# A change to a kernel

A Trainium2 kernel in raw Bass. Each change is traced through the code before it is run; then its result is given, and at the end why.

## The kernel

This version passes the check below. Parts that the changes do not touch are left out, as marked.

~~~python
from contextlib import ExitStack
import concourse.bass as bass
from concourse import mybir
F32 = mybir.dt.float32
F32R = mybir.dt.float32r
BF16 = mybir.dt.bfloat16
ALU = mybir.AluOpType
ACT = mybir.ActivationFunctionType
AX_X = mybir.AxisListType.X
P = 128
NB, L, D = 8, 256, 256
TOK = NB * L
LT = L // P
DT = D // P
CH = 3 * D // P
FO = 64
HID = 1024
HT = HID // P
HQ, HKV, DH = 16, 4, 16
G = HQ // HKV
QV = HQ * DH + HKV * DH
E, EH, HS = 64, 32, 64
TOPK, CAP = 6, 128
EPT = P // EH
ET = E // EPT
LN_EPS = 1e-5
RMS_EPS = 1.1920929e-07
TWO_PI = 6.283185307179586
TWO_PI_HI = 6.28125
TWO_PI_LO = TWO_PI - TWO_PI_HI
PI_SAFE = 3.1415925
ROUND = 12582912.0
MATS = ["ident", "cos_t", "msin_t", "cos_w", "msin_w", "icos", "imsin", "sumsel", "tri", "ones", "had"]
def mixed_kernel(nc, x, xT, w_in, b_in, short_w, short_b, mlp_w0, mlp_b0, freq, mlp_w1, mlp_b1, mlp_w2, mlp_b2,
                 mlp_w3, filter_bias, w_out, b_out, w1, w3, w2, wqv, wo, wgate, ws_up, ws_down,
                 we_gate, we_val, we_down, mats, decay, pos_emb, expert_sel, out):
    with ExitStack() as ctx:
        def sb(name, shape, dt=F32):
            return ctx.enter_context(nc.sbuf_tensor(name, shape, dt))
        def sem(name):
            return ctx.enter_context(nc.semaphore(name))
        mat = {n: sb("m_" + n, [P, P]) for n in MATS}
        pos_sb = sb("pos_sb", [3, L])
        bin_sb = sb("bin_sb", [P, CH])
        sw = sb("sw", [P, 3, CH])
# ... lines 46 to 50 left out
        m3 = sb("m3", [FO, D])
        mb = sb("mb", [FO, 4])
        fb = sb("fb", [1, D])
        wout = sb("wout", [P, DT, D])
        bout = sb("bout", [P, D])
        wqv_sb = sb("wqv_sb", [P, DT, QV])
        wo_sb = sb("wo_sb", [P, G, D])
        wg_sb = sb("wg_sb", [P, DT, E])
        wsu = sb("wsu", [P, DT, 2 * HS])
        wsd = sb("wsd", [HS, D])
        rms_eps = sb("rms_eps", [P, HQ + HKV])
        mhalf = sb("mhalf", [P, HQ + HKV])
        ln_eps = sb("ln_eps", [P, LT])
        scratch = sb("scratch", [P, 1])
        def views(store, *shapes):
            got, at_word = [], 0
            for shape in shapes:
                n = 1
                for d in shape:
                    n *= d
                piece = store[:, at_word:at_word + n]
                dims = " ".join("abc"[:len(shape)])
                if len(shape) > 1:
                    piece = piece.rearrange(f"p ({dims}) -> p {dims}", **dict(zip("abc", shape)))
                got.append(piece)
                at_word += n
            return got
        store_a = sb("store_a", [P, 2 * DT * E * EH])
        weg, wev = views(store_a, (DT, E * EH), (DT, E * EH))
        win, u, uc, vT, vtok, Vr, Vi, Yr, pr0 = views(
            store_a, (DT, 3 * D), (CH, L + 2), (CH, L), (DT, L), (LT, D), (LT, D), (LT, D), (LT, D), (LT, D))
        store_b = sb("store_b", [P, 2 * DT * HID + HT * D])
        w1_sb, w3_sb, w2_sb = views(store_b, (DT, HID), (DT, HID), (HT, D))
        wed, esel_all = views(store_b, (ET, D), (ET, P))
        esel = esel_all[0:E]
        store_c = sb("store_c", [P, ET * L])
        w2_tmp, _ = views(store_c, (HT, D), (HT, D))
        prob = views(store_c, (HKV, 2 * L), (HKV, 2 * L))
        hT2, = views(store_c, (ET, L))
        xtok = sb("xtok", [P, NB * LT, D])
        xT0 = sb("xT0", [P, DT, TOK])
        x3T = xT0
        gateT = sb("gateT", [E, TOK])
        arg = sb("arg", [FO, L])
        turns = sb("turns", [FO, L])
        hf = sb("hf", [FO, L])
        Kr = sb("Kr", [P, 2, D])
        Ki = sb("Ki", [P, 2, D])
        Yi = sb("Yi", [P, LT, D])
        pr = [pr0] + [sb(f"pr{n}", [P, LT, D]) for n in (1, 2, 3)]
        yx = sb("yx", [P, DT, L])
        lnA, lnA_in = sb("lnA", [P, LT, D]), sb("lnA_in", [P, LT, D])
        x1T = sb("x1T", [P, DT, L])
        th = sb("th", [P, 2, L])
        hT = sb("hT", [P, HT, L])
        lnB, lnB_in = sb("lnB", [P, LT, D]), sb("lnB_in", [P, LT, D])
# ... lines 107 to 113 left out
        QT = sb("QT", [P, HKV, 2, L], F32R)
        KT = sb("KT", [P, HKV, L], F32R)
# ... lines 116 to 119 left out
        lnC, lnC_in = sb("lnC", [P, LT, D]), sb("lnC_in", [P, LT, D])
# ... lines 121 to 125 left out
        top = sb("top", [P, LT, 8])
        tsum = sb("tsum", [P, LT])
        picked = sb("picked", [P, LT, E], BF16)
        before = sb("before", [P, E], BF16)
        onesb = sb("onesb", [P, P], BF16)
        trib = sb("trib", [P, P], BF16)
        wtok = sb("wtok", [P, LT, P])
        stat = {k: sb("stat" + k, [P, LT, 6]) for k in "ABRD"}
        mv = {k: sb("mv" + k, [P, LT, 2]) for k in "ABRD"}
        rstd = {k: sb("rstd" + k, [P, LT]) for k in "ABRD"}
        lnD = lnB
        hs = sb("hs", [HS, L])
        ps = ctx.enter_context(nc.psum_tensor("ps", [P, 8, 512], F32))
        bank = [ps[:, n, :] for n in range(8)]
        s_mat, s_filt, s_wa, s_x, s_xT, s_wb, s_w2l, s_wc, s_wd = (sem("s_" + n) for n in (
            "mat", "filt", "wa", "x", "xT", "wb", "w2l", "wc", "wd"))
        s_out = sem("s_out")
        i_dve, i_pool, i_pe, i_act = (sem("i_" + n) for n in ("dve", "pool", "pe", "act"))
        i_w2 = sem("i_w2")
# ... lines 145 to 150 left out
        names = """a_full a_free a_u a_conv a_vT a_vtok a_Vr a_Yr a_Yi a_yx a_ln a_x1T a_dve a_pool a_var a_rstd a_kept a_Vi a_pool2
                   b_full b_free b_th b_g b_h b_ln b_x2T b_dve b_pool b_var b_rstd b_kept
                   c_qv c_sq c_ms c_rs c_q c_v c_qt c_qtc c_s c_p c_pv c_y c_den c_ssum c_yn c_wo c_ss c_rms c_wod c_tr c_x3
                   c_dve c_pool r_pool r_var r_rstd r_kept r_ln c_lg c_sc c_pick c_pos c_posd c_w c_wtr c_gateT c_before c_cnt c_ql r_dve
                   d_full d_free d_th d_h d_hs d_acc d_accd d_dve d_pool d_var d_rstd d_ln d_act d_g""".split()
        S = {n: sem(n) for n in names}
        class Chain:
            def __init__(self, eng, s, per=None):
                self.eng, self.s, self.per, self.n = eng, s, per, 0
            def begin(self, b):
                if self.n and self.per is None:
                    self.per = self.n
                self.b, self.n = b, 0
            def link(self, ins):
                self.n += 1
                ins.then_inc(self.s, 1)
            def settle(self):
                self.eng.wait_ge(self.s, self.n if self.per is None else self.b * self.per + self.n)
        def at(eng, name, b, k, per):
            eng.wait_ge(S[name], b * per + k)
        def ago(eng, name, b, k, per):
            if not (isinstance(b, int) and b == 0):
                eng.wait_ge(S[name], (b - 1) * per + k)
        def hold():
            nc.vector.memset(scratch[:, :], 0.0)
        def tiles(b):
            return bass.ds(b * LT, LT)
        def toks(b):
            return bass.ds(b * L, L)
        def halves(t):
            return t.rearrange("p (a n) -> p a n", a=2)
        ORDER = """B.up0 R.ln1 A.u0 C.qv R.ln2 B.up1 R.tr A.u1 B.up2 R.logit B.up3 C.q A.u2 B.up4 C.qt A.vT R.route
                   B.up5 A.real B.up6 A.imag B.up7 C.s0 B.down0 C.s1 A.back C.s2 A.out A.ln1 C.s3 C.s4 A.ln2 A.tr
                   C.den B.down1 B.ln1 R.pos C.out C.square B.ln2 B.tr R.weight""".split()
        def layers(eng, steps):
            def turn(a, b, c, r):
                for step in ORDER:
                    n = {"A": a, "B": b, "C": c, "R": r}[step[0]]
                    if n is not None and step in steps:
                        steps[step](n)
            turn(0, None, None, None)
            turn(1, 0, None, None)
            turn(2, 1, 0, None)
            turn(3, 2, 1, 0)
            with eng.Fori(4, NB) as i:
                turn(i, i - 1, i - 2, i - 3)
            turn(None, NB - 1, NB - 2, NB - 3)
            turn(None, None, NB - 1, NB - 2)
            turn(None, None, None, NB - 1)
        def used(eng, name, b, j):
            if j >= 2:
                at(eng, name, b, j - 1, ET + 1)
            else:
                ago(eng, name, b, ET + j, ET + 1)
        def each_batch(eng, step):
            step(0)
            with eng.Fori(1, NB) as b:
                step(b)
        block = ctx.enter_context(nc.Block())
        @block.sync
        def _(sp):
            for n, name in enumerate(MATS):
                sp.dma_start(mat[name][:, :], mats[n]).then_inc(s_mat, 16)
            for dst, src in ((pos_sb[:, :], pos_emb), (m0[:, :], mlp_w0), (m1[:, :], mlp_w1), (m2[:, :], mlp_w2),
                             (m3[:, :], mlp_w3), (mb[:, 0:1], mlp_b0), (mb[:, 1:2], mlp_b1), (mb[:, 2:3], mlp_b2),
                             (mb[:, 3:4], freq), (fb[:, :], filter_bias), (decay_sb[:, :, :], decay)):
                sp.dma_start(dst, src).then_inc(s_filt, 16)
            sp.dma_start(w2_sb[:, :, :], w2).then_inc(s_w2l, 16)
            for dst, src in ((w1_sb, w1), (w3_sb, w3)):
                sp.dma_start(dst[:, :, :], src).then_inc(s_wb, 16)
            for dst, src in ((wqv_sb[:, :, :], wqv), (wo_sb[:, :, :], wo), (wg_sb[:, :, :], wgate)):
                sp.dma_start(dst, src).then_inc(s_wc, 16)
            for dst, src in ((wsu[:, :, :], ws_up), (wsd[:, :], ws_down)):
                sp.dma_start(dst, src).then_inc(s_wd, 16)
            at(sp, "a_full", NB - 1, 9, 9)
            for dst, src in ((weg, we_gate), (wev, we_val)):
                sp.dma_start(dst, src).then_inc(s_wd, 16)
            at(sp, "b_full", NB - 1, 9, 10)
            for dst, src in ((esel, expert_sel), (wed, we_down)):
                sp.dma_start(dst, src).then_inc(s_wd, 16)
            with sp.Fori(0, NB) as b:
                at(sp, "d_ln", b, 2, 2)
                sp.dma_start(out[:, tiles(b), :], lnD[:, :, :]).then_inc(s_out, 16)
            sp.wait_ge(s_out, 16 * NB)
        @block.scalar
        def _(act):
            act.dma_start(xT0[:, :, :], xT).then_inc(s_xT, 16)
            for dst, src in ((win[:, :, :], w_in), (bin_sb[:, :], b_in), (sw[:, :, :], short_w),
                             (sbias[:, :], short_b), (wout[:, :, :], w_out), (bout[:, :], b_out)):
                act.dma_start(dst, src).then_inc(s_wa, 16)
            act.dma_start(xtok[:, :, :], x).then_inc(s_x, 16)
            for k in range(3):
                act.wait_ge(i_dve, 6 * (k + 1))
# ... lines 244 to 255 left out
            def a_vtok(b):
                at(act, "a_full", b, 4, 9)
                nc.scalar.activation(vtok[:, :, :], halves(bank[0]), ACT.Copy).then_inc(S["a_vtok"], 1)
# ... lines 259 to 268 left out
            def b_th(b, h):
                at(act, "b_full", b, h + 1, 10)
                if h >= 2:
                    at(act, "b_g", b, h - 1, 8)
                else:
                    ago(act, "b_g", b, h + 7, 8)
                nc.scalar.activation(th[:, h % 2, :], bank[1 + h % 2][:, 0:L], ACT.Tanh, scale=0.5)\
                    .then_inc(S["b_th"], 1)
# ... lines 277 to 302 left out
            def c_exp(b, n):
                at(act, "c_s", b, n + 1, 4)
                if n >= 2:
                    at(act, "c_pv", b, n - 1, 4)
                else:
                    ago(act, "c_pv", b, n + 3, 4)
                for h in range(0, HKV, 2):
                    last = nc.scalar.activation(prob[n % 2][:, h:h + 2, :], ps[:, 3 + h:5 + h, :], ACT.Exp)
                last.then_inc(S["c_p"], 1)
# ... lines 312 to 327 left out
            def c_gateT(b):
                at(act, "c_wtr", b, 1, 1)
                nc.scalar.activation(gateT[:, toks(b)], bank[7][0:E, 0:L], ACT.Copy).then_inc(S["c_gateT"], 1)
            layers(act, {"A.u0": lambda b: a_u(b, 0), "A.u1": lambda b: a_u(b, 1), "A.u2": lambda b: a_u(b, 2),
                         "A.vT": a_vtok, "A.real": lambda b: a_spec(b, 0), "A.imag": lambda b: a_spec(b, 1),
                         "A.tr": a_x1T, "B.tr": b_x2T, "C.qv": c_sq, "C.qt": c_qtc, "C.square": c_ss,
                         "R.tr": c_x3, "R.logit": c_sc, "R.weight": c_gateT,
                         **{f"B.up{h}": lambda b, h=h: b_th(b, h) for h in range(HT)},
                         **{f"C.s{n}": lambda b, n=n: c_exp(b, n) for n in range(4)}})
            at(act, "b_g", NB - 1, 8, 8)
            def d_gates(b):
                for j in range(ET + 1):
                    at(act, "d_full", b, j + 1, ET + 1)
                    used(act, "d_g", b, j)
                    n = P if j < ET else HS
                    nc.scalar.activation(th[0:n, j % 2, :], bank[2 * (j % 2)][0:n, 0:L], ACT.Tanh, scale=0.5)\
                        .then_inc(S["d_th"], 1)
            each_batch(act, d_gates)
        @block.tensor
        def _(pe):
            mm, tr = nc.tensor.matmul, nc.tensor.transpose
            ident = mat["ident"]
            pe.wait_ge(s_mat, 16 * len(MATS))
            pe.wait_ge(s_filt, 16 * 11)
            mm(bank[0][0:FO, 0:L], m0[:, :], pos_sb[:, :], start=True, stop=True).then_inc(i_pe, 1)
            pe.wait_ge(i_act, 1)
# ... lines 354 to 426 left out
            def b_up(b, h):
                if h == 0:
                    at(pe, "a_x1T", b, 1, 1)
                if h >= 2:
                    at(pe, "b_h", b, h - 1, 8)
                elif h == 0:
                    ago(pe, "b_free", b, 1, 1)
                else:
                    ago(pe, "b_x2T", b, 1, 1)
                for q, w in enumerate((w1_sb, w3_sb)):
                    for c in range(DT):
                        last = mm(halves(bank[1 + h % 2])[:, q, :], w[:, c, h * P:(h + 1) * P], x1T[:, c, :],
                                  start=c == 0, stop=c == DT - 1)
                last.then_inc(S["b_full"], 1)
# ... lines 441 to 539 left out
            def s_then_pv(n):
                def step(b):
                    if n < 4:
                        c_s(b, n)
                    if n:
                        c_pv(b, n - 1)
                return step
# ... lines 547 to 551 left out
                        "R.tr": c_tr, "R.logit": c_lg, "R.pos": c_pos, "R.weight": c_wtr,
                        **{f"B.up{h}": lambda b, h=h: b_up(b, h) for h in range(HT)},
                        **{f"C.s{n}": s_then_pv(n) for n in range(5)}})
            pe.wait_ge(s_wd, 16 * 6)
            at(pe, "c_gateT", NB - 1, 1, 1)
            at(pe, "c_wod", NB - 1, 1, 1)
            def down(b, j):
                at(pe, "d_h", b, j + 1, ET + 1)
                if j == 0:
                    ago(pe, "d_accd", b, 1, 1)
                for t in range(LT):
                    h = hT2[:, j, t * P:(t + 1) * P] if j < ET else hs[:, t * P:(t + 1) * P]
                    w = wed[:, j, :] if j < ET else wsd[:, :]
                    last = mm(bank[4 + t][:, 0:D], h, w, start=j == 0, stop=j == ET)
                if j == ET:
                    last.then_inc(S["d_acc"], 1)
            def d_experts(b):
                for j in range(ET + 1):
                    if j >= 2:
                        down(b, j - 2)
                    else:
                        used(pe, "d_h", b, j)
                    o = halves(bank[2 * (j % 2)])
                    if j < ET:
                        for q, w in enumerate((weg, wev)):
                            for c in range(DT):
                                mm(o[:, q, :], w[:, c, j * P:(j + 1) * P], x3T[:, c, toks(b)],
                                   start=c == 0, stop=c == DT - 1)
                        last = mm(bank[1 + 2 * (j % 2)][:, 0:L], esel[:, j, :], gateT[:, toks(b)],
                                  start=True, stop=True)
                    else:
                        for q in range(2):
                            for c in range(DT):
                                last = mm(o[0:HS, q, :], wsu[:, c, (1 - q) * HS:(2 - q) * HS], x3T[:, c, toks(b)],
                                          start=c == 0, stop=c == DT - 1)
                    last.then_inc(S["d_full"], 1)
                down(b, ET - 1)
                down(b, ET)
            each_batch(pe, d_experts)
        @block.vector
        def _(dve):
            V = nc.vector
            setup = Chain(dve, i_dve)
            setup.begin(0)
            dve.wait_ge(s_filt, 16 * 11)
            for k in range(3):
                dve.wait_ge(i_pe, k + 1)
# ... lines 599 to 701 left out
            def b_h(b, h):
                ch = chains["B"]
                if h == 0:
                    ch.begin(b)
                    ago(dve, "b_full", b, 9, 10)
                at(dve, "b_th", b, h + 1, 8)
                o = halves(bank[1 + h % 2])
                V.scalar_tensor_tensor(out=hT[:, h, :], in0=th[:, h % 2, :], scalar=1.0, in1=o[:, 0, :],
                                       op0=ALU.add, op1=ALU.mult).then_inc(S["b_g"], 1)
                at(dve, "b_g", b, h + 1, 8)
                V.tensor_tensor(hT[:, h, :], hT[:, h, :], o[:, 1, :], ALU.mult).then_inc(S["b_h"], 1)
# ... lines 713 to 760 left out
            def c_y(b, p):
                at(dve, "c_pv", b, 2 * p + 2, 4)
                if p == 0:
                    ago(dve, "c_wo", b, 1, 1)
                V.tensor_copy(yT[:, 2 * p:2 * p + 2, :], halves(bank[7])).then_inc(S["c_y"], 1)
# ... lines 766 to 836 left out
                         "C.s4": lambda b: c_y(b, 1), "C.den": c_yn, "C.square": c_ln,
                         "R.ln1": r_ln, "R.ln2": r_ln2, "R.route": c_route, "R.pos": c_w,
                         **{f"B.up{h}": lambda b, h=h: b_h(b, h) for h in range(HT)}})
            at(dve, "r_kept", NB - 1, 1, 1)
            def d_hidden(b):
                for j in range(ET + 1):
                    at(dve, "d_th", b, j + 1, ET + 1)
                    n = P if j < ET else HS
                    o = halves(bank[2 * (j % 2)])
                    h = hT2[:, j, :] if j < ET else hs[:, :]
                    if j == 0:
                        ago(dve, "d_acc", b, 1, 1)
                    V.scalar_tensor_tensor(out=h, in0=th[0:n, j % 2, :], scalar=1.0, in1=o[0:n, 0, :],
                                           op0=ALU.add, op1=ALU.mult).then_inc(S["d_g"], 1)
                    at(dve, "d_g", b, j + 1, ET + 1)
                    if j < ET:
                        V.tensor_tensor(h, h, o[:, 1, :], ALU.mult).then_inc(S["d_dve"], 1)
                        at(dve, "d_dve", b, j + 1, ET + LT)
                        V.tensor_tensor(h, h, bank[1 + 2 * (j % 2)][:, 0:L], ALU.mult).then_inc(S["d_h"], 1)
                    else:
                        V.scalar_tensor_tensor(out=h, in0=h, scalar=0.5, in1=o[0:HS, 1, :],
                                               op0=ALU.mult, op1=ALU.mult).then_inc(S["d_h"], 1)
                at(dve, "d_acc", b, 1, 1)
                for t in range(LT):
                    last = V.tensor_tensor(lnC_in[:, t, :], bank[4 + t][:, 0:D],
                                           xtok[:, bass.ds(b * LT + t, 1), :].rearrange("p o d -> p (o d)"), ALU.add)
                last.then_inc(S["d_accd"], 1)
                at(dve, "d_accd", b, 1, 1)
                for t in range(LT):
                    V.bn_stats(stat["D"][:, t, :], lnC_in[:, t, :]).then_inc(S["d_dve"], 1)
                at(dve, "d_dve", b, ET + LT, ET + LT)
                hold()
                for t in range(LT):
                    last = V.bn_aggr(mv["D"][:, t, :], stat["D"][:, t, :])
                last.then_inc(S["d_var"], 1)
                at(dve, "d_var", b, 1, 1)
                at(dve, "d_rstd", b, 1, 1)
                if not (isinstance(b, int) and b == 0):
                    dve.wait_ge(s_out, 16 * b)
                for t in range(LT):
                    V.tensor_scalar(lnD[:, t, :], lnC_in[:, t, :], mv["D"][:, t, 0:1], rstd["D"][:, t:t + 1],
                                    ALU.subtract, ALU.mult).then_inc(S["d_ln"], 1)
            each_batch(dve, d_hidden)
        @block.gpsimd
        def _(pool):
            Gp = nc.gpsimd
            pool.wait_ge(s_mat, 16 * len(MATS))
            Gp.tensor_copy(onesb[:, :], mat["ones"][:, :])
            Gp.tensor_copy(trib[:, :], mat["tri"][:, :])
# ... lines 886 to 911 left out
            def rstd_of(key, b):
                k = key.lower()
                at(pool, k + "_var", b, 1, 1)
                ago(pool, k + "_ln", b, 2, 2)
                Gp.tensor_tensor(out=rstd[key][:, :], in0=mv[key][:, :, 1], in1=ln_eps[:, :], op=ALU.add)\
                    .then_inc(S[k + "_pool"], 1)
                at(pool, k + "_pool", b, 1, 1)
                Gp.tensor_tensor(out=rstd[key][:, :], in0=rstd[key][:, :], in1=mhalf[:, 0:LT], op=ALU.pow)\
                    .then_inc(S[k + "_rstd"], 1)
# ... lines 921 to 944 left out
            def a_rows(b):
                keep("A", b, lnA)
            def b_rows(b):
                keep("B", b, lnB)
# ... lines 949 to 965 left out
            def r_rows(b):
                keep("R", b, lnC)
            def c_before(b):
# ... lines 969 to 972 left out
                Gp.tensor_tensor(out=before[:, :], in0=before[:, :], in1=picked[:, 1, :], op=ALU.add)\
                    .then_inc(S["c_before"], 1)
            layers(pool, {"A.imag": a_Yi, "A.ln1": lambda b: rstd_of("A", b), "A.ln2": a_rows,
                          "B.ln1": lambda b: rstd_of("B", b), "B.ln2": b_rows, "C.qv": c_rs, "C.square": c_rows,
                          "R.ln1": lambda b: rstd_of("R", b), "R.ln2": r_rows, "R.pos": c_before})
            def d_power(b):
                at(pool, "d_var", b, 1, 1)
                ago(pool, "d_ln", b, 2, 2)
                Gp.tensor_tensor(out=rstd["D"][:, :], in0=mv["D"][:, :, 1], in1=ln_eps[:, :], op=ALU.add)\
                    .then_inc(S["d_pool"], 1)
                at(pool, "d_pool", b, 1, 1)
                Gp.tensor_tensor(out=rstd["D"][:, :], in0=rstd["D"][:, :], in1=mhalf[:, 0:LT], op=ALU.pow)\
                    .then_inc(S["d_rstd"], 1)
            each_batch(pool, d_power)
def kernel(**inputs):
    import math
    import numpy as np
# ... lines 990 to 992 left out
    v = {n: np.asarray(a) for n, a in inputs.items()}
    def rows(a):
        return a.reshape(-1, P, a.shape[-1]).transpose(1, 0, 2)
    wo = v["L1_attn_Wo"].reshape(HKV, 2, 2, DH, D).transpose(0, 3, 2, 1, 4).reshape(HKV, DH, G, D)
    wo_pad = np.zeros((HKV, 32, G, D), wo.dtype)
    wo_pad[:, :DH] = wo
    up = v["L1_ffn_w_up"].transpose(1, 0, 2)
    x = v["L0_attn_x"].reshape(TOK, D)
    laid = {
        "x": rows(x), "xT": rows(x.T),
# ... lines 1003 to 1010 left out
        "w1": rows(v["L0_ffn_W1"].T), "w3": rows(v["L0_ffn_W3"].T), "w2": rows(v["L0_ffn_W2"].T),
        "wqv": rows(np.concatenate([v["L1_attn_Wq"], v["L1_attn_Wv"]], axis=1)),
        "wo": wo_pad.reshape(P, G, D), "wgate": rows(v["L1_ffn_w_gate"]),
        "ws_up": rows(v["L1_ffn_w_shared_up"]), "ws_down": v["L1_ffn_w_shared_down"],
        "we_gate": rows(up[:, :, :EH].reshape(D, E * EH)), "we_val": rows(up[:, :, EH:].reshape(D, E * EH)),
        "we_down": rows(v["L1_ffn_w_down"].reshape(E * EH, D)),
    }
    t, k = np.arange(P, dtype=np.float64), np.arange(P, dtype=np.float64) + 0.5
    angle = 2 * np.pi / L * t[:, None] * k[None, :]
# ... lines 1020 to 1034 left out
    laid["mats"] = np.stack([square[m] for m in MATS]).astype(np.float32)
    laid["pos_emb"] = np.stack([pos, np.cos(ang), -np.sin(ang)]).astype(np.float32)
    laid["decay"] = rows(np.exp(-pos[:, None] * deltas[None, :]).astype(np.float32))
    e = np.arange(E)[:, None, None]
    laid["expert_sel"] = (e == EPT * np.arange(ET)[None, :, None] + n[None, None, :] // EH).astype(np.float32)
    order = ["x", "xT", "w_in", "b_in", "short_w", "short_b", "mlp_w0", "mlp_b0", "freq", "mlp_w1", "mlp_b1",
             "mlp_w2", "mlp_b2", "mlp_w3", "filter_bias", "w_out", "b_out", "w1", "w3", "w2", "wqv", "wo", "wgate",
             "ws_up", "ws_down", "we_gate", "we_val", "we_down", "mats", "decay", "pos_emb", "expert_sel"]
    arrays, args = {}, []
    for name in order:
        a = np.ascontiguousarray(laid[name])
        arrays["in_" + name] = a
        args.append(nc.dram_tensor("in_" + name, a.shape, mybir.dt.from_np(a.dtype), kind="ExternalInput").ap())
    out = nc.dram_tensor("out_0", (TOK, D), F32, kind="ExternalOutput").ap()
# ... lines 1049 to 1052 left out
~~~

## The check

Each version is built for the chip and then run in the instruction-level simulator with its race detector on. The run must end, and the outputs must be finite and agree with the reference within bounds. A version can fail by a data race, a semaphore race, a deadlock, NaN or inf, wrong values, a read of memory that it has not written, or a refusal by the build. The simulator fills memory that was never written with NaN and refuses most reads of bytes that still belong to an earlier tile.

## Change 1, to the kernel above

~~~diff
--- before.py
+++ after.py
@@ -30,15 +30,42 @@
 TWO_PI_LO = TWO_PI - TWO_PI_HI
 PI_SAFE = 3.1415925
 ROUND = 12582912.0
+EW = 3 * D + P
+STAGES = 8
+SLOTS = 5
 MATS = ["ident", "cos_t", "msin_t", "cos_w", "msin_w", "icos", "imsin", "sumsel", "tri", "ones", "had"]
 def mixed_kernel(nc, x, xT, w_in, b_in, short_w, short_b, mlp_w0, mlp_b0, freq, mlp_w1, mlp_b1, mlp_w2, mlp_b2,
-                 mlp_w3, filter_bias, w_out, b_out, w1, w3, w2, wqv, wo, wgate, ws_up, ws_down,
-                 we_gate, we_val, we_down, mats, decay, pos_emb, expert_sel, out):
+                 mlp_w3, filter_bias, w_out, b_out, w1, w3, w2, wqv, wo, wgate,
+                 mats, decay, pos_emb, wexp, out):
     with ExitStack() as ctx:
+        layers_memory = ExitStack()
         def sb(name, shape, dt=F32):
+            return layers_memory.enter_context(nc.sbuf_tensor(name, shape, dt))
+        def keep_sb(name, shape, dt=F32):
             return ctx.enter_context(nc.sbuf_tensor(name, shape, dt))
         def sem(name):
             return ctx.enter_context(nc.semaphore(name))
+        xtok = keep_sb("xtok", [P, NB * LT, D])
+        xT0 = keep_sb("xT0", [P, DT, TOK])
+        x3T = xT0
+        gateT = keep_sb("gateT", [E, TOK])
+        mhalf = keep_sb("mhalf", [P, HQ + HKV])
+        ln_eps = keep_sb("ln_eps", [P, LT])
+        scratch = keep_sb("scratch", [P, 1])
+        stat = {k: keep_sb("stat" + k, [P, LT, 6]) for k in "ABRD"}
+        mv = {k: keep_sb("mv" + k, [P, LT, 2]) for k in "ABRD"}
+        rstd = {k: keep_sb("rstd" + k, [P, LT]) for k in "ABRD"}
+        win = sb("win", [P, DT, 3 * D])
+        u = sb("u", [P, CH, L + 2])
+        uc = sb("uc", [P, CH, L])
+        vT = sb("vT", [P, DT, L])
+        vtok, Vr, Vi, Yr, Yi = (sb(n, [P, LT, D]) for n in ("vtok", "Vr", "Vi", "Yr", "Yi"))
+        pr = [sb(f"pr{n}", [P, LT, D]) for n in range(4)]
+        Kr = sb("Kr", [P, 2, D])
+        Ki = sb("Ki", [P, 2, D])
+        yx = sb("yx", [P, DT, L])
+        lnA, lnA_in = sb("lnA", [P, LT, D]), sb("lnA_in", [P, LT, D])
+        wout = sb("wout", [P, DT, D])
         mat = {n: sb("m_" + n, [P, P]) for n in MATS}
         pos_sb = sb("pos_sb", [3, L])
         bin_sb = sb("bin_sb", [P, CH])
@@ -51,17 +78,11 @@
         m3 = sb("m3", [FO, D])
         mb = sb("mb", [FO, 4])
         fb = sb("fb", [1, D])
-        wout = sb("wout", [P, DT, D])
         bout = sb("bout", [P, D])
         wqv_sb = sb("wqv_sb", [P, DT, QV])
         wo_sb = sb("wo_sb", [P, G, D])
         wg_sb = sb("wg_sb", [P, DT, E])
-        wsu = sb("wsu", [P, DT, 2 * HS])
-        wsd = sb("wsd", [HS, D])
         rms_eps = sb("rms_eps", [P, HQ + HKV])
-        mhalf = sb("mhalf", [P, HQ + HKV])
-        ln_eps = sb("ln_eps", [P, LT])
-        scratch = sb("scratch", [P, 1])
         def views(store, *shapes):
             got, at_word = [], 0
             for shape in shapes:
@@ -75,31 +96,13 @@
                 got.append(piece)
                 at_word += n
             return got
-        store_a = sb("store_a", [P, 2 * DT * E * EH])
-        weg, wev = views(store_a, (DT, E * EH), (DT, E * EH))
-        win, u, uc, vT, vtok, Vr, Vi, Yr, pr0 = views(
-            store_a, (DT, 3 * D), (CH, L + 2), (CH, L), (DT, L), (LT, D), (LT, D), (LT, D), (LT, D), (LT, D))
-        store_b = sb("store_b", [P, 2 * DT * HID + HT * D])
-        w1_sb, w3_sb, w2_sb = views(store_b, (DT, HID), (DT, HID), (HT, D))
-        wed, esel_all = views(store_b, (ET, D), (ET, P))
-        esel = esel_all[0:E]
-        store_c = sb("store_c", [P, ET * L])
+        w1_sb, w3_sb, w2_sb = sb("w1_sb", [P, DT, HID]), sb("w3_sb", [P, DT, HID]), sb("w2_sb", [P, HT, D])
+        store_c = sb("store_c", [P, 2 * HT * D])
         w2_tmp, _ = views(store_c, (HT, D), (HT, D))
         prob = views(store_c, (HKV, 2 * L), (HKV, 2 * L))
-        hT2, = views(store_c, (ET, L))
-        xtok = sb("xtok", [P, NB * LT, D])
-        xT0 = sb("xT0", [P, DT, TOK])
-        x3T = xT0
-        gateT = sb("gateT", [E, TOK])
         arg = sb("arg", [FO, L])
         turns = sb("turns", [FO, L])
         hf = sb("hf", [FO, L])
-        Kr = sb("Kr", [P, 2, D])
-        Ki = sb("Ki", [P, 2, D])
-        Yi = sb("Yi", [P, LT, D])
-        pr = [pr0] + [sb(f"pr{n}", [P, LT, D]) for n in (1, 2, 3)]
-        yx = sb("yx", [P, DT, L])
-        lnA, lnA_in = sb("lnA", [P, LT, D]), sb("lnA_in", [P, LT, D])
         x1T = sb("x1T", [P, DT, L])
         th = sb("th", [P, 2, L])
         hT = sb("hT", [P, HT, L])
@@ -130,15 +133,24 @@
         onesb = sb("onesb", [P, P], BF16)
         trib = sb("trib", [P, P], BF16)
         wtok = sb("wtok", [P, LT, P])
-        stat = {k: sb("stat" + k, [P, LT, 6]) for k in "ABRD"}
-        mv = {k: sb("mv" + k, [P, LT, 2]) for k in "ABRD"}
-        rstd = {k: sb("rstd" + k, [P, LT]) for k in "ABRD"}
-        lnD = lnB
-        hs = sb("hs", [HS, L])
+        layers_memory.close()
+        def d_sb(name, shape, dt=F32):
+            return keep_sb("mix_" + name, shape, dt)
+        stage = d_sb("stage", [P, STAGES, EW])
+        whi = d_sb("whi", [P, ET + 1, EW], F32R)
+        wlo = d_sb("wlo", [P, ET + 1, 3 * D], F32R)
+        xhi = d_sb("xhi", [P, DT, L], F32R)
+        xlo = d_sb("xlo", [P, DT, L], F32R)
+        ghl = d_sb("ghl", [P, L], F32R)
+        dth = d_sb("dth", [P, SLOTS, L])
+        dh = d_sb("dh", [P, SLOTS, L])
+        hhi = d_sb("hhi", [P, SLOTS, L], F32R)
+        hlo = d_sb("hlo", [P, SLOTS, L], F32R)
+        lnD, lnD_in = d_sb("lnD", [P, LT, D]), d_sb("lnD_in", [P, LT, D])
         ps = ctx.enter_context(nc.psum_tensor("ps", [P, 8, 512], F32))
         bank = [ps[:, n, :] for n in range(8)]
-        s_mat, s_filt, s_wa, s_x, s_xT, s_wb, s_w2l, s_wc, s_wd = (sem("s_" + n) for n in (
-            "mat", "filt", "wa", "x", "xT", "wb", "w2l", "wc", "wd"))
+        s_mat, s_filt, s_wa, s_x, s_xT, s_wb, s_w2l, s_wc, s_we = (sem("s_" + n) for n in (
+            "mat", "filt", "wa", "x", "xT", "wb", "w2l", "wc", "we"))
         s_out = sem("s_out")
         i_dve, i_pool, i_pe, i_act = (sem("i_" + n) for n in ("dve", "pool", "pe", "act"))
         i_w2 = sem("i_w2")
@@ -152,7 +164,7 @@
                    b_full b_free b_th b_g b_h b_ln b_x2T b_dve b_pool b_var b_rstd b_kept
                    c_qv c_sq c_ms c_rs c_q c_v c_qt c_qtc c_s c_p c_pv c_y c_den c_ssum c_yn c_wo c_ss c_rms c_wod c_tr c_x3
                    c_dve c_pool r_pool r_var r_rstd r_kept r_ln c_lg c_sc c_pick c_pos c_posd c_w c_wtr c_gateT c_before c_cnt c_ql r_dve
-                   d_full d_free d_th d_h d_hs d_acc d_accd d_dve d_pool d_var d_rstd d_ln d_act d_g""".split()
+                   d_full d_th d_g d_dve d_h d_hh d_hl d_down d_xh d_x d_wh d_w d_accd d_pool d_var d_rstd d_ln d_stat""".split()
         S = {n: sem(n) for n in names}
         class Chain:
             def __init__(self, eng, s, per=None):
@@ -197,15 +209,27 @@
             turn(None, NB - 1, NB - 2, NB - 3)
             turn(None, None, NB - 1, NB - 2)
             turn(None, None, None, NB - 1)
-        def used(eng, name, b, j):
-            if j >= 2:
-                at(eng, name, b, j - 1, ET + 1)
-            else:
-                ago(eng, name, b, ET + j, ET + 1)
+        TILES = ET + 1
+        def slot(j):
+            return j % (SLOTS - 1) if j < ET else SLOTS - 1
+        def layers_through(eng):
+            at(eng, "c_gateT", NB - 1, 1, 1)
+            at(eng, "c_w", NB - 1, 1, 1)
+            at(eng, "r_kept", NB - 1, 1, 1)
+            at(eng, "c_before", NB - 1, 1, 1)
         def each_batch(eng, step):
             step(0)
             with eng.Fori(1, NB) as b:
                 step(b)
+        def first(b):
+            return isinstance(b, int) and b == 0
+        def h_free(eng, b, j):
+            if j == ET:
+                ago(eng, "d_down", b, TILES, TILES)
+            elif j < SLOTS - 1:
+                ago(eng, "d_down", b, j + ET - SLOTS + 2, TILES)
+            else:
+                at(eng, "d_down", b, j - SLOTS + 2, TILES)
         block = ctx.enter_context(nc.Block())
         @block.sync
         def _(sp):
@@ -220,18 +244,16 @@
                 sp.dma_start(dst[:, :, :], src).then_inc(s_wb, 16)
             for dst, src in ((wqv_sb[:, :, :], wqv), (wo_sb[:, :, :], wo), (wg_sb[:, :, :], wgate)):
                 sp.dma_start(dst, src).then_inc(s_wc, 16)
-            for dst, src in ((wsu[:, :, :], ws_up), (wsd[:, :], ws_down)):
-                sp.dma_start(dst, src).then_inc(s_wd, 16)
             at(sp, "a_full", NB - 1, 9, 9)
-            for dst, src in ((weg, we_gate), (wev, we_val)):
-                sp.dma_start(dst, src).then_inc(s_wd, 16)
-            at(sp, "b_full", NB - 1, 9, 10)
-            for dst, src in ((esel, expert_sel), (wed, we_down)):
-                sp.dma_start(dst, src).then_inc(s_wd, 16)
+            at(sp, "a_kept", NB - 1, 1, 1)
+            for j in range(TILES):
+                if j >= STAGES:
+                    sp.wait_ge(S["d_w"], j - STAGES + 1)
+                sp.dma_start(stage[:, j % STAGES, :], wexp[j]).then_inc(s_we, 16)
             with sp.Fori(0, NB) as b:
                 at(sp, "d_ln", b, 2, 2)
                 sp.dma_start(out[:, tiles(b), :], lnD[:, :, :]).then_inc(s_out, 16)
-            sp.wait_ge(s_out, 16 * NB)
+            sp.wait_ge(s_out, 16 * (NB + 1))
         @block.scalar
         def _(act):
             act.dma_start(xT0[:, :, :], xT).then_inc(s_xT, 16)
@@ -334,15 +356,49 @@
                          "R.tr": c_x3, "R.logit": c_sc, "R.weight": c_gateT,
                          **{f"B.up{h}": lambda b, h=h: b_th(b, h) for h in range(HT)},
                          **{f"C.s{n}": lambda b, n=n: c_exp(b, n) for n in range(4)}})
-            at(act, "b_g", NB - 1, 8, 8)
-            def d_gates(b):
-                for j in range(ET + 1):
-                    at(act, "d_full", b, j + 1, ET + 1)
-                    used(act, "d_g", b, j)
-                    n = P if j < ET else HS
-                    nc.scalar.activation(th[0:n, j % 2, :], bank[2 * (j % 2)][0:n, 0:L], ACT.Tanh, scale=0.5)\
-                        .then_inc(S["d_th"], 1)
-            each_batch(act, d_gates)
+            layers_through(act)
+            def d_split_w(j):
+                act.wait_ge(s_we, 16 * (j + 1))
+                nc.scalar.activation(whi[:, j, :], stage[:, j % STAGES, :], ACT.Copy).then_inc(S["d_wh"], 1)
+            def d_xhi(b):
+                if not first(b):
+                    at(act, "d_full", b - 1, TILES, TILES)
+                nc.scalar.activation(ghl[0:E, :], gateT[:, toks(b)], ACT.Copy)
+                nc.scalar.activation(xhi[:, :, :], x3T[:, :, toks(b)], ACT.Copy).then_inc(S["d_xh"], 1)
+            def d_tanh(b, j):
+                at(act, "d_full", b, j + 1, TILES)
+                if j < SLOTS - 1 or j == ET:
+                    ago(act, "d_g", b, j + ET - SLOTS + 2 if j < ET else TILES, TILES)
+                else:
+                    at(act, "d_g", b, j - SLOTS + 2, TILES)
+                g = halves(bank[2 * (j % 2)] if j < ET else bank[7])[:, 0, :]
+                nc.scalar.activation(dth[:, slot(j), :], g, ACT.Tanh, scale=0.5).then_inc(S["d_th"], 1)
+            def d_hhi(b, j):
+                at(act, "d_h", b, j + 1, TILES)
+                h_free(act, b, j)
+                nc.scalar.activation(hhi[:, slot(j), :], dh[:, slot(j), :], ACT.Copy).then_inc(S["d_hh"], 1)
+            def d_act(b):
+                if first(b):
+                    d_split_w(0)
+                d_xhi(b)
+                if first(b):
+                    d_split_w(1)
+                    d_split_w(2)
+                else:
+                    d_tanh(b - 1, ET)
+                    d_hhi(b - 1, ET - 1)
+                for j in range(ET):
+                    d_tanh(b, j)
+                    if j:
+                        d_hhi(b, j - 1)
+                    elif not first(b):
+                        d_hhi(b - 1, ET)
+                    if first(b) and j + 3 < TILES:
+                        d_split_w(j + 3)
+            each_batch(act, d_act)
+            d_tanh(NB - 1, ET)
+            d_hhi(NB - 1, ET - 1)
+            d_hhi(NB - 1, ET)
         @block.tensor
         def _(pe):
             mm, tr = nc.tensor.matmul, nc.tensor.transpose
@@ -552,42 +608,53 @@
                         "R.tr": c_tr, "R.logit": c_lg, "R.pos": c_pos, "R.weight": c_wtr,
                         **{f"B.up{h}": lambda b, h=h: b_up(b, h) for h in range(HT)},
                         **{f"C.s{n}": s_then_pv(n) for n in range(5)}})
-            pe.wait_ge(s_wd, 16 * 6)
-            at(pe, "c_gateT", NB - 1, 1, 1)
-            at(pe, "c_wod", NB - 1, 1, 1)
+            layers_through(pe)
+            def up(b, j):
+                if first(b):
+                    pe.wait_ge(S["d_w"], j + 1)
+                if j == 0:
+                    at(pe, "d_x", b, 1, 1)
+                if j == ET:
+                    ago(pe, "d_h", b, TILES, TILES)
+                elif j >= 2:
+                    at(pe, "d_h", b, j - 1, TILES)
+                else:
+                    ago(pe, "d_h", b, ET - 1 + j, TILES)
+                o = halves(bank[2 * (j % 2)] if j < ET else bank[7])
+                for q in range(2):
+                    for c in range(DT):
+                        cols = slice(q * D + c * P, q * D + (c + 1) * P)
+                        for n, (w, v) in enumerate(((wlo, xhi), (whi, xhi), (whi, xlo))):
+                            last = mm(o[:, q, :], w[:, j, cols], v[:, c, :], start=c + n == 0,
+                                      stop=c == DT - 1 and n == 2)
+                if j < ET:
+                    last = mm(bank[1 + 2 * (j % 2)][:, 0:L], whi[:, j, 3 * D:EW], ghl[:, :], start=True, stop=True)
+                last.then_inc(S["d_full"], 1)
             def down(b, j):
-                at(pe, "d_h", b, j + 1, ET + 1)
+                at(pe, "d_hh", b, j + 1, TILES)
+                at(pe, "d_hl", b, j + 1, TILES)
                 if j == 0:
                     ago(pe, "d_accd", b, 1, 1)
                 for t in range(LT):
-                    h = hT2[:, j, t * P:(t + 1) * P] if j < ET else hs[:, t * P:(t + 1) * P]
-                    w = wed[:, j, :] if j < ET else wsd[:, :]
-                    last = mm(bank[4 + t][:, 0:D], h, w, start=j == 0, stop=j == ET)
-                if j == ET:
-                    last.then_inc(S["d_acc"], 1)
-            def d_experts(b):
-                for j in range(ET + 1):
-                    if j >= 2:
-                        down(b, j - 2)
-                    else:
-                        used(pe, "d_h", b, j)
-                    o = halves(bank[2 * (j % 2)])
-                    if j < ET:
-                        for q, w in enumerate((weg, wev)):
-                            for c in range(DT):
-                                mm(o[:, q, :], w[:, c, j * P:(j + 1) * P], x3T[:, c, toks(b)],
-                                   start=c == 0, stop=c == DT - 1)
-                        last = mm(bank[1 + 2 * (j % 2)][:, 0:L], esel[:, j, :], gateT[:, toks(b)],
-                                  start=True, stop=True)
-                    else:
-                        for q in range(2):
-                            for c in range(DT):
-                                last = mm(o[0:HS, q, :], wsu[:, c, (1 - q) * HS:(2 - q) * HS], x3T[:, c, toks(b)],
-                                          start=c == 0, stop=c == DT - 1)
-                    last.then_inc(S["d_full"], 1)
-                down(b, ET - 1)
-                down(b, ET)
-            each_batch(pe, d_experts)
+                    rows = slice(t * P, (t + 1) * P)
+                    for n, (h, w) in enumerate(((hhi, whi), (hhi, wlo), (hlo, whi))):
+                        last = mm(bank[4 + t][:, 0:D], h[:, slot(j), rows], w[:, j, 2 * D:3 * D],
+                                  start=j + n == 0, stop=j == ET and n == 2)
+                last.then_inc(S["d_down"], 1)
+            def d_pe(b):
+                if not first(b):
+                    down(b - 1, ET - 3)
+                    down(b - 1, ET - 2)
+                for j in range(ET):
+                    if j >= 3:
+                        down(b, j - 3)
+                    elif j and not first(b):
+                        down(b - 1, ET - 2 + j)
+                    up(b, j)
+                up(b, ET)
+            each_batch(pe, d_pe)
+            for j in range(ET - 3, TILES):
+                down(NB - 1, j)
         @block.vector
         def _(dve):
             V = nc.vector
@@ -837,46 +904,88 @@
                          "C.s4": lambda b: c_y(b, 1), "C.den": c_yn, "C.square": c_ln,
                          "R.ln1": r_ln, "R.ln2": r_ln2, "R.route": c_route, "R.pos": c_w,
                          **{f"B.up{h}": lambda b, h=h: b_h(b, h) for h in range(HT)}})
-            at(dve, "r_kept", NB - 1, 1, 1)
-            def d_hidden(b):
-                for j in range(ET + 1):
-                    at(dve, "d_th", b, j + 1, ET + 1)
-                    n = P if j < ET else HS
-                    o = halves(bank[2 * (j % 2)])
-                    h = hT2[:, j, :] if j < ET else hs[:, :]
-                    if j == 0:
-                        ago(dve, "d_acc", b, 1, 1)
-                    V.scalar_tensor_tensor(out=h, in0=th[0:n, j % 2, :], scalar=1.0, in1=o[0:n, 0, :],
-                                           op0=ALU.add, op1=ALU.mult).then_inc(S["d_g"], 1)
-                    at(dve, "d_g", b, j + 1, ET + 1)
-                    if j < ET:
-                        V.tensor_tensor(h, h, o[:, 1, :], ALU.mult).then_inc(S["d_dve"], 1)
-                        at(dve, "d_dve", b, j + 1, ET + LT)
-                        V.tensor_tensor(h, h, bank[1 + 2 * (j % 2)][:, 0:L], ALU.mult).then_inc(S["d_h"], 1)
-                    else:
-                        V.scalar_tensor_tensor(out=h, in0=h, scalar=0.5, in1=o[0:HS, 1, :],
-                                               op0=ALU.mult, op1=ALU.mult).then_inc(S["d_h"], 1)
-                at(dve, "d_acc", b, 1, 1)
-                for t in range(LT):
-                    last = V.tensor_tensor(lnC_in[:, t, :], bank[4 + t][:, 0:D],
+            layers_through(dve)
+            V.memset(scratch[:, :], 0.0).then_inc(s_out, 16)
+            def d_rest_w(j):
+                dve.wait_ge(S["d_wh"], j + 1)
+                V.tensor_tensor(wlo[:, j, :], stage[:, j % STAGES, 0:3 * D], whi[:, j, 0:3 * D].bitcast(F32),
+                                ALU.subtract).then_inc(S["d_w"], 1)
+            def d_xlo(b):
+                at(dve, "d_xh", b, 1, 1)
+                V.tensor_tensor(ghl[E:P, :], gateT[:, toks(b)], ghl[0:E, :].bitcast(F32), ALU.subtract)
+                V.tensor_tensor(xlo[:, :, :], x3T[:, :, toks(b)], xhi[:, :, :].bitcast(F32), ALU.subtract)\
+                    .then_inc(S["d_x"], 1)
+            def d_hidden(b, j):
+                at(dve, "d_th", b, j + 1, TILES)
+                if j == ET:
+                    ago(dve, "d_hl", b, TILES, TILES)
+                    ago(dve, "d_hh", b, TILES, TILES)
+                elif j < SLOTS - 1:
+                    ago(dve, "d_hl", b, j + ET - SLOTS + 2, TILES)
+                    ago(dve, "d_hh", b, j + ET - SLOTS + 2, TILES)
+                else:
+                    at(dve, "d_hl", b, j - SLOTS + 2, TILES)
+                    at(dve, "d_hh", b, j - SLOTS + 2, TILES)
+                o = halves(bank[2 * (j % 2)] if j < ET else bank[7])
+                h = dh[:, slot(j), :]
+                V.scalar_tensor_tensor(out=h, in0=dth[:, slot(j), :], scalar=1.0, in1=o[:, 0, :],
+                                       op0=ALU.add, op1=ALU.mult).then_inc(S["d_g"], 1)
+                at(dve, "d_g", b, j + 1, TILES)
+                if j < ET:
+                    V.tensor_tensor(h, h, o[:, 1, :], ALU.mult).then_inc(S["d_dve"], 1)
+                    at(dve, "d_dve", b, j + 1, ET)
+                    V.tensor_tensor(h, h, bank[1 + 2 * (j % 2)][:, 0:L], ALU.mult).then_inc(S["d_h"], 1)
+                else:
+                    V.scalar_tensor_tensor(out=h, in0=h, scalar=0.5, in1=o[:, 1, :],
+                                           op0=ALU.mult, op1=ALU.mult).then_inc(S["d_h"], 1)
+            def d_sum(b):
+                at(dve, "d_down", b, TILES, TILES)
+                for t in range(LT):
+                    last = V.tensor_tensor(lnD_in[:, t, :], bank[4 + t][:, 0:D],
                                            xtok[:, bass.ds(b * LT + t, 1), :].rearrange("p o d -> p (o d)"), ALU.add)
                 last.then_inc(S["d_accd"], 1)
+            def d_stats(b):
                 at(dve, "d_accd", b, 1, 1)
                 for t in range(LT):
-                    V.bn_stats(stat["D"][:, t, :], lnC_in[:, t, :]).then_inc(S["d_dve"], 1)
-                at(dve, "d_dve", b, ET + LT, ET + LT)
+                    last = V.bn_stats(stat["D"][:, t, :], lnD_in[:, t, :])
+                last.then_inc(S["d_stat"], 1)
+                at(dve, "d_stat", b, 1, 1)
                 hold()
                 for t in range(LT):
                     last = V.bn_aggr(mv["D"][:, t, :], stat["D"][:, t, :])
                 last.then_inc(S["d_var"], 1)
+            def d_norm(b):
                 at(dve, "d_var", b, 1, 1)
                 at(dve, "d_rstd", b, 1, 1)
-                if not (isinstance(b, int) and b == 0):
-                    dve.wait_ge(s_out, 16 * b)
-                for t in range(LT):
-                    V.tensor_scalar(lnD[:, t, :], lnC_in[:, t, :], mv["D"][:, t, 0:1], rstd["D"][:, t:t + 1],
+                dve.wait_ge(s_out, 16 * (b + 1))
+                for t in range(LT):
+                    V.tensor_scalar(lnD[:, t, :], lnD_in[:, t, :], mv["D"][:, t, 0:1], rstd["D"][:, t:t + 1],
                                     ALU.subtract, ALU.mult).then_inc(S["d_ln"], 1)
-            each_batch(dve, d_hidden)
+            def d_dve(b):
+                if first(b):
+                    d_rest_w(0)
+                d_xlo(b)
+                if first(b):
+                    d_rest_w(1)
+                    d_rest_w(2)
+                else:
+                    d_hidden(b - 1, ET)
+                for j in range(ET):
+                    d_hidden(b, j)
+                    if first(b) and j + 3 < TILES:
+                        d_rest_w(j + 3)
+                    if not first(b):
+                        if j == 1:
+                            d_sum(b - 1)
+                        elif j == 2:
+                            d_stats(b - 1)
+                        elif j == 4:
+                            d_norm(b - 1)
+            each_batch(dve, d_dve)
+            d_hidden(NB - 1, ET)
+            d_sum(NB - 1)
+            d_stats(NB - 1)
+            d_norm(NB - 1)
         @block.gpsimd
         def _(pool):
             Gp = nc.gpsimd
@@ -975,15 +1084,28 @@
             layers(pool, {"A.imag": a_Yi, "A.ln1": lambda b: rstd_of("A", b), "A.ln2": a_rows,
                           "B.ln1": lambda b: rstd_of("B", b), "B.ln2": b_rows, "C.qv": c_rs, "C.square": c_rows,
                           "R.ln1": lambda b: rstd_of("R", b), "R.ln2": r_rows, "R.pos": c_before})
+            layers_through(pool)
+            def d_hlo(b, j):
+                at(pool, "d_hh", b, j + 1, TILES)
+                Gp.tensor_tensor(out=hlo[:, slot(j), :], in0=dh[:, slot(j), :], in1=hhi[:, slot(j), :].bitcast(F32),
+                                 op=ALU.subtract).then_inc(S["d_hl"], 1)
             def d_power(b):
                 at(pool, "d_var", b, 1, 1)
-                ago(pool, "d_ln", b, 2, 2)
                 Gp.tensor_tensor(out=rstd["D"][:, :], in0=mv["D"][:, :, 1], in1=ln_eps[:, :], op=ALU.add)\
                     .then_inc(S["d_pool"], 1)
                 at(pool, "d_pool", b, 1, 1)
                 Gp.tensor_tensor(out=rstd["D"][:, :], in0=rstd["D"][:, :], in1=mhalf[:, 0:LT], op=ALU.pow)\
                     .then_inc(S["d_rstd"], 1)
-            each_batch(pool, d_power)
+            def d_pool(b):
+                if not first(b):
+                    d_hlo(b - 1, ET)
+                for j in range(ET):
+                    d_hlo(b, j)
+                    if j == 2 and not first(b):
+                        d_power(b - 1)
+            each_batch(pool, d_pool)
+            d_hlo(NB - 1, ET)
+            d_power(NB - 1)
 def kernel(**inputs):
     import math
     import numpy as np
@@ -996,7 +1118,19 @@
     wo = v["L1_attn_Wo"].reshape(HKV, 2, 2, DH, D).transpose(0, 3, 2, 1, 4).reshape(HKV, DH, G, D)
     wo_pad = np.zeros((HKV, 32, G, D), wo.dtype)
     wo_pad[:, :DH] = wo
-    up = v["L1_ffn_w_up"].transpose(1, 0, 2)
+    up = v["L1_ffn_w_up"]
+    n = np.arange(P)
+    wexp = np.zeros((ET + 1, P, EW), up.dtype)
+    for q, part in enumerate((up[:, :, :EH], up[:, :, EH:])):
+        a = part.reshape(ET, EPT, DT, P, EH).transpose(0, 3, 2, 1, 4)
+        wexp[:ET, :, q * D:(q + 1) * D] = a.reshape(ET, P, D)
+    wexp[:ET, :, 2 * D:3 * D] = v["L1_ffn_w_down"].reshape(ET, P, D)
+    wexp[:ET, :, 3 * D:] = n[None, :, None] % E == EPT * np.arange(ET)[:, None, None] + n[None, None, :] // EH
+    shared = v["L1_ffn_w_shared_up"].reshape(DT, P, 2, HS)
+    for q in range(2):
+        for c in range(DT):
+            wexp[ET, :, q * D + c * P:q * D + c * P + HS] = shared[c, :, 1 - q]
+    wexp[ET, :HS, 2 * D:3 * D] = v["L1_ffn_w_shared_down"]
     x = v["L0_attn_x"].reshape(TOK, D)
     laid = {
         "x": rows(x), "xT": rows(x.T),
@@ -1011,9 +1145,7 @@
         "w1": rows(v["L0_ffn_W1"].T), "w3": rows(v["L0_ffn_W3"].T), "w2": rows(v["L0_ffn_W2"].T),
         "wqv": rows(np.concatenate([v["L1_attn_Wq"], v["L1_attn_Wv"]], axis=1)),
         "wo": wo_pad.reshape(P, G, D), "wgate": rows(v["L1_ffn_w_gate"]),
-        "ws_up": rows(v["L1_ffn_w_shared_up"]), "ws_down": v["L1_ffn_w_shared_down"],
-        "we_gate": rows(up[:, :, :EH].reshape(D, E * EH)), "we_val": rows(up[:, :, EH:].reshape(D, E * EH)),
-        "we_down": rows(v["L1_ffn_w_down"].reshape(E * EH, D)),
+        "wexp": wexp,
     }
     t, k = np.arange(P, dtype=np.float64), np.arange(P, dtype=np.float64) + 0.5
     angle = 2 * np.pi / L * t[:, None] * k[None, :]
@@ -1035,11 +1167,9 @@
     laid["mats"] = np.stack([square[m] for m in MATS]).astype(np.float32)
     laid["pos_emb"] = np.stack([pos, np.cos(ang), -np.sin(ang)]).astype(np.float32)
     laid["decay"] = rows(np.exp(-pos[:, None] * deltas[None, :]).astype(np.float32))
-    e = np.arange(E)[:, None, None]
-    laid["expert_sel"] = (e == EPT * np.arange(ET)[None, :, None] + n[None, None, :] // EH).astype(np.float32)
     order = ["x", "xT", "w_in", "b_in", "short_w", "short_b", "mlp_w0", "mlp_b0", "freq", "mlp_w1", "mlp_b1",
              "mlp_w2", "mlp_b2", "mlp_w3", "filter_bias", "w_out", "b_out", "w1", "w3", "w2", "wqv", "wo", "wgate",
-             "ws_up", "ws_down", "we_gate", "we_val", "we_down", "mats", "decay", "pos_emb", "expert_sel"]
+             "mats", "decay", "pos_emb", "wexp"]
     arrays, args = {}, []
     for name in order:
         a = np.ascontiguousarray(laid[name])
~~~

### Trace

1. Hunks in the diff's order.
 - Constants: EW = 3·256+128 = 896, STAGES 8, SLOTS 5. The arguments for the expert weights become one `wexp`.
 - Memory: `sb` goes into `layers_memory`, while `keep_sb` holds xtok, xT0, gateT, mhalf, ln_eps, scratch, stat, mv and rstd. The A buffers become separate tensors, and store_a, store_b, wsu, wsd and hs go.
 - After `layers_memory.close()`, stage, whi, wlo, xhi, xlo, ghl, dth, dh, hhi, hlo, lnD and lnD_in reuse the bytes.
 - Semaphores: s_wd becomes s_we, and the d_ names change.
 - Helpers: slot, layers_through, first, h_free.
 - SP: 17 loads into 8 stage slots on s_we; the final s_out wait grows by 16.
 - ScalarE: weight split, xhi and ghl, tanh, hhi.
 - TensorE: three-product up into banks 0-3 and 7, down into banks 4 and 5.
 - VectorE: s_out seed, wlo, xlo, hidden, sum, stats, norm.
 - GpSimd: hlo and power.
 - Host: wexp layout and argument order.

2. Space, in bytes per partition. Kept: xtok 16384, xT0 16384, gateT 8192, mhalf 80, ln_eps 8, scratch 4, stat 192, mv 64, rstd 32, together 41340. Second phase: stage 28672, whi 17·896·4 = 60928, wlo 17·768·4 = 52224, xhi and xlo 4096, ghl 1024, dth, dh, hhi and hlo 20480, lnD and lnD_in 4096, together 171520. The total is 212860, against about 208 KiB = 212992 usable in the Trainium skill's SBUF page. It fits by 132 bytes unpadded. Rounding each small tensor up to 32 bytes would give 213152, which is too much. The raw allocator's rounding is not printed, so a refusal stays possible but unproved.

3. Does stage overwrite live layer data? Layer memory begins with win 6144, u 6192, uc 6144, vT 2048 (20528), then vtok, Vr, Vi and Yr, reaching 28720. Stage's 28672 bytes end inside Yr. SP waits on `a_full` at 9 of the last batch and on `a_kept`. The A steps themselves are partly left out; on the printed names these buffers all feed the A output that these two waits follow. Everything beyond stage is written only after `layers_through`, which waits for the last c_gateT, c_w, r_kept and c_before, the closing R work of ScalarE, VectorE and GpSimd. TensorE's c_wtr precedes c_gateT.

4. Stage reuse. Load j ≥ 8 waits `S["d_w"], j - STAGES + 1`: j=8 waits 1, j=16 waits 9. VectorE's d_rest_w(0) reads stage slot 0 and waits d_wh, so ScalarE's read is done too. The WAR side is ordered.

5. Stage RAW side. SP issues `dma_start(stage[:, j % STAGES, :], wexp[j]).then_inc(s_we, 16)` for j=0..7 with no wait between them. ScalarE runs `act.wait_ge(s_we, 16 * (j + 1))`, so it waits 16 for tile 0, 32 for tile 1 and 48 for tile 2. Does 16 prove that tile 0 landed? Each load is 128 partitions and runs on 16 engines, each posting +1 on its own. The Trainium skill's DMA page says that with two DMAs in flight on one semaphore a wait for 16·(k+1) can pass before DMA k has landed, because a later DMA's early engine completions fill the count. Being on one SP queue does not order completion between engines. For example, engines 0-14 may give tile 0 fifteen increments, and engine 0's increment for tile 1 makes 16 while engine 15 still owes tile 0. The wait has several possible sets of increments that meet it.

6. Is some other line able to order tile 0's load before its read? d_split_w(0) waits only s_we before reading `stage[:, 0, :]`. layers_through names layer semaphores only, and SP does not wait between loads. Later trips have the same shape: at tile 8, slots 1..7 may still be in flight. The printed load semaphores of the earlier version are grouped, w2 having its own s_w2l, and the old expert loads were awaited by TensorE as the total `s_wd, 16 * 6`, which no partial set can meet. Here the waits are partial counts with eight loads outstanding. Nothing closes it.

7. s_out also mixes sources: `V.memset(scratch...).then_inc(s_out, 16)` and the output DMA. d_norm(0) waits 16, which only the memset can supply, since DMA 0 needs d_ln = 2 after that norm. d_norm(1) waits 32, the memset plus DMA 0, and DMA 1 is not yet issued. The end wait 144 is 16·9. This one is ordered.

8. Slots. For j<4, the former user of slot j is j+12 of the previous batch, count j+13, and j+ET-SLOTS+2 = j+13. For 4≤j<16 it is j-4, count j-3. dth waits d_g, dh waits d_hl and d_hh, and hhi waits d_down; hlo follows d_hh and inherits that wait. `ago(b-1, TILES)` at b=1 gives (1-2)·17+17 = 0, which is harmless.

9. Banks. up(b,2) on banks 0 and 1 waits d_h for tile 0, after tanh and all VectorE reads. up(1,0) waits 15, tile 14's last read; up(1,1) waits 16. Bank 7 waits the previous TILES. down(b,0) waits d_accd. The two q groups in one bank run one after the other, so the second start flag cannot spoil a partial sum.

10. Progress at the batch turn. ScalarE's xhi(1) needs d_full 17; TensorE reaches up(0,16) after down(0,12), whose hh and hl are 13. Then down(0,13), down(0,14) and up(1,0) follow; hhi(0,15) and hhi(0,16) allow down(0,15) and down(0,16) before up(1,2). VectorE's d_sum(0) after hidden(1,1) gets d_down 17, and down(1,0) follows it. GpSimd's d_power(0) comes after hlo(1,2), and d_norm(0) after hidden(1,4). The last batch drains with down(13..16). No cycle appears.

11. Values and operands. `n % E` stacks the selector twice for ghl's high rows (ScalarE, partitions 0-63) and remainder rows (VectorE, partitions 64-127). Both inputs of that subtraction start at partition 0. wexp's expert axes give column c·128+e·32+h, as before. Shared columns 64-127 are zeros, so h is zero there, and all bytes are loaded. GpSimd touches no PSUM. Removing `ago(pool, "d_ln")` is covered: d_var(b) follows d_norm(b-1) on VectorE.

12. Weighing. Slots, banks, batch turn and layout hold. The close SBUF total is a lesser risk. The fault on the printed lines is s_we: a wait for 16·(j+1) can be met by increments of later loads while tile j is unfinished, on the very first tile. The forecast is a report of a semaphore race at ScalarE's s_we wait.

Verdict before the run: it fails with a semaphore race (chance of passing: 27 in 100).

### Result

The version was refused by the build.

~~~text
AssertionError: ran out of SBUF while allocating tensor mix_lnD_in (dt.float32[128, 2, 256]); need 2048B, have 1728B (base=227616, top=229344)
  line 1179, in kernel: mixed_kernel(nc, *args, out.rearrange("(t p) d -> p t d", p=P))
  line 149, in mixed_kernel: lnD, lnD_in = d_sb("lnD", [P, LT, D]), d_sb("lnD_in", [P, LT, D])
  line 138, in d_sb: return keep_sb("mix_" + name, shape, dt)
  line 45, in keep_sb: return ctx.enter_context(nc.sbuf_tensor(name, shape, dt))
~~~

## Trying a fix

Allocating mix_lnD_in needs 2048 B per partition, but top 229344 minus base 227616 leaves 1728, a shortfall of 320. Step 2 saw the narrow margin but left the rounding unproved. The change keeps all stat, mv and rstd tensors, although the second phase uses only key "D". Rounded to 32 bytes, A, B and R hold 3·(64+32+32) = 384. Moving them to the end of layer memory suffices; placed before `win`, they would lie under early `stage` loads. Two further faults are closed: step 5's shared `s_we`, by one semaphore per stage slot, and the helper name `first`, which a left-out TensorE line likely binds to a string, so `first(b)` in `d_pe` raises "'str' object is not callable". It becomes `opening` everywhere.

~~~diff
--- before.py
+++ after.py
@@ -53,7 +53,7 @@
         ln_eps = keep_sb("ln_eps", [P, LT])
         scratch = keep_sb("scratch", [P, 1])
-        stat = {k: keep_sb("stat" + k, [P, LT, 6]) for k in "ABRD"}
-        mv = {k: keep_sb("mv" + k, [P, LT, 2]) for k in "ABRD"}
-        rstd = {k: keep_sb("rstd" + k, [P, LT]) for k in "ABRD"}
+        stat = {"D": keep_sb("statD", [P, LT, 6])}
+        mv = {"D": keep_sb("mvD", [P, LT, 2])}
+        rstd = {"D": keep_sb("rstdD", [P, LT])}
         win = sb("win", [P, DT, 3 * D])
         u = sb("u", [P, CH, L + 2])
@@ -134,4 +134,7 @@
         trib = sb("trib", [P, P], BF16)
         wtok = sb("wtok", [P, LT, P])
+        stat.update({k: sb("stat" + k, [P, LT, 6]) for k in "ABR"})
+        mv.update({k: sb("mv" + k, [P, LT, 2]) for k in "ABR"})
+        rstd.update({k: sb("rstd" + k, [P, LT]) for k in "ABR"})
         layers_memory.close()
         def d_sb(name, shape, dt=F32):
@@ -150,6 +153,7 @@
         ps = ctx.enter_context(nc.psum_tensor("ps", [P, 8, 512], F32))
         bank = [ps[:, n, :] for n in range(8)]
-        s_mat, s_filt, s_wa, s_x, s_xT, s_wb, s_w2l, s_wc, s_we = (sem("s_" + n) for n in (
-            "mat", "filt", "wa", "x", "xT", "wb", "w2l", "wc", "we"))
+        s_mat, s_filt, s_wa, s_x, s_xT, s_wb, s_w2l, s_wc = (sem("s_" + n) for n in (
+            "mat", "filt", "wa", "x", "xT", "wb", "w2l", "wc"))
+        s_we = [sem(f"s_we{n}") for n in range(STAGES)]
         s_out = sem("s_out")
         i_dve, i_pool, i_pe, i_act = (sem("i_" + n) for n in ("dve", "pool", "pe", "act"))
@@ -222,5 +226,5 @@
             with eng.Fori(1, NB) as b:
                 step(b)
-        def first(b):
+        def opening(b):
             return isinstance(b, int) and b == 0
         def h_free(eng, b, j):
@@ -250,5 +254,5 @@
                 if j >= STAGES:
                     sp.wait_ge(S["d_w"], j - STAGES + 1)
-                sp.dma_start(stage[:, j % STAGES, :], wexp[j]).then_inc(s_we, 16)
+                sp.dma_start(stage[:, j % STAGES, :], wexp[j]).then_inc(s_we[j % STAGES], 16)
             with sp.Fori(0, NB) as b:
                 at(sp, "d_ln", b, 2, 2)
@@ -359,8 +363,8 @@
             layers_through(act)
             def d_split_w(j):
-                act.wait_ge(s_we, 16 * (j + 1))
+                act.wait_ge(s_we[j % STAGES], 16 * (j // STAGES + 1))
                 nc.scalar.activation(whi[:, j, :], stage[:, j % STAGES, :], ACT.Copy).then_inc(S["d_wh"], 1)
             def d_xhi(b):
-                if not first(b):
+                if not opening(b):
                     at(act, "d_full", b - 1, TILES, TILES)
                 nc.scalar.activation(ghl[0:E, :], gateT[:, toks(b)], ACT.Copy)
@@ -379,8 +383,8 @@
                 nc.scalar.activation(hhi[:, slot(j), :], dh[:, slot(j), :], ACT.Copy).then_inc(S["d_hh"], 1)
             def d_act(b):
-                if first(b):
+                if opening(b):
                     d_split_w(0)
                 d_xhi(b)
-                if first(b):
+                if opening(b):
                     d_split_w(1)
                     d_split_w(2)
@@ -392,7 +396,7 @@
                     if j:
                         d_hhi(b, j - 1)
-                    elif not first(b):
+                    elif not opening(b):
                         d_hhi(b - 1, ET)
-                    if first(b) and j + 3 < TILES:
+                    if opening(b) and j + 3 < TILES:
                         d_split_w(j + 3)
             each_batch(act, d_act)
@@ -611,5 +615,5 @@
             layers_through(pe)
             def up(b, j):
-                if first(b):
+                if opening(b):
                     pe.wait_ge(S["d_w"], j + 1)
                 if j == 0:
@@ -643,5 +647,5 @@
                 last.then_inc(S["d_down"], 1)
             def d_pe(b):
-                if not first(b):
+                if not opening(b):
                     down(b - 1, ET - 3)
                     down(b - 1, ET - 2)
@@ -649,5 +653,5 @@
                     if j >= 3:
                         down(b, j - 3)
-                    elif j and not first(b):
+                    elif j and not opening(b):
                         down(b - 1, ET - 2 + j)
                     up(b, j)
@@ -963,8 +967,8 @@
                                     ALU.subtract, ALU.mult).then_inc(S["d_ln"], 1)
             def d_dve(b):
-                if first(b):
+                if opening(b):
                     d_rest_w(0)
                 d_xlo(b)
-                if first(b):
+                if opening(b):
                     d_rest_w(1)
                     d_rest_w(2)
@@ -973,7 +977,7 @@
                 for j in range(ET):
                     d_hidden(b, j)
-                    if first(b) and j + 3 < TILES:
+                    if opening(b) and j + 3 < TILES:
                         d_rest_w(j + 3)
-                    if not first(b):
+                    if not opening(b):
                         if j == 1:
                             d_sum(b - 1)
@@ -1098,9 +1102,9 @@
                     .then_inc(S["d_rstd"], 1)
             def d_pool(b):
-                if not first(b):
+                if not opening(b):
                     d_hlo(b - 1, ET)
                 for j in range(ET):
                     d_hlo(b, j)
-                    if j == 2 and not first(b):
+                    if j == 2 and not opening(b):
                         d_power(b - 1)
             each_batch(pool, d_pool)
~~~

With 32-byte rounding the base falls by 384 to 227232, leaving 2112 bytes for the 2048 needed. Per-slot semaphores order each reuse through `d_w`, so no later load can fill an earlier wait; seven more semaphores are a small cost. The renamed helper no longer meets the string. Left-out layer lines, other clashing names, the memset increment of 16 and the batch turn remain the main risks. Chance of passing: 68 in 100.

The patched version passed the check.

The run confirms that the patched version builds and passes the check; it was not run on a chip. The patch cures the shortage and keeps all eight stage slots. No run tested the `s_we` hunks or the rename alone. The clash over `first` rests on a left-out line, and "'str' object is not callable" stands in no printed result. Only 64 of the counted bytes stay free.

## Why change 1 failed

The deciding rule is that an allocation fits only if the bytes it needs are no more than those between the base and the top; the build's message applies it. The base counts what is still open, so closing the layer memory frees nothing that `keep_sb` holds. Before the change, the large second-phase buffers, `weg`, `wev`, `wed`, `esel_all` and `hT2`, were views of stores that the layers also used, so they took almost no space of their own.

On a chip. The build refuses this version, so no program exists and nothing reaches a chip.

The trace in hindsight. Step 2 reached the cause and then let it go: "It fits by 132 bytes unpadded." It computed 213152 with rounding, saw that this is too much, and called the refusal "possible but unproved". It also took the approximate 208 KiB as a budget of exactly 212992. If the total is 213152 with rounding, the shortfall of 320 puts the room at 212832, which is less than even the unpadded 212860. Tiles drawn from a pool are padded to 32 bytes per partition in SBUF, a hint that rounding was the likelier case here too. A 132-byte margin should have outranked everything later, because the build comes before any run.

Step 12 therefore ranked wrongly: it put the `s_we` race first and called the space total "a lesser risk". The reasoning of steps 5 and 6 agrees with the Trainium skill's DMA page on two DMAs sharing a semaphore, but no run tested it. The patched version has one `s_we` semaphore per slot, and a slot is reloaded only after its `d_w` wait.

To carry over. When a change fills SBUF to within a few hundred bytes of the limit, round each small tensor up to 32 bytes before comparing, treat an approximate budget as approximate, and rank the build's refusal ahead of any fault at run time.
